# Four-layer graph network: hyperbolic attention, typed, relational and pairwise edge messages

A Trainium2 kernel in Tile, and a series of changes to it. Each change is traced through the code, then its result is given.

`sort_edges` runs twice, by `src` and by `dst`: it counts the edges of each bucket of `CH` node blocks, ranks them with VectorE scans, and scatters one record per edge into `rec_s` or `rec_d`, which were filled beforehand with location -1.0 and zeros. Each edge pass then walks batches of `BE` = 1024 records. `distances`, `typed`, `related` and `pairs` gather node rows by indirect DMA, and `attention` reloads what `distances` stored. One-hot matmuls in PSUM expand a bucket's rows or sum the messages, and every pass but `distances` adds its sums to `acc`. Node passes between them normalise rows, run TensorE matmuls, and store the next gather tables in DRAM. Pools open and close around each phase, and the recorded reads and writes of tiles and DRAM tensors order the engines. In the checked run `z.nblk` is 392 and `z.ew` is 12,896, with 8 and 32 edge types.

## The inputs

The reference program's inputs, by name, type and shape:

~~~text
x: float32 [50000, 64]
src: int32 [1650000]
dst: int32 [1650000]
edge_type_32: int32 [1650000]
edge_type_8: int32 [1650000]
edge_weight: float32 [1650000]
L0_gnn_weight: float32 [64, 64]
L1_gnn_W: float32 [8, 64, 64]
L2_gnn_basis: float32 [30, 64, 64]
L2_gnn_coeff: float32 [32, 30]
L2_gnn_self_weight: float32 [64, 64]
L2_gnn_bias: float32 [64]
L3_gnn_W: float32 [64, 128]
L3_gnn_bn_gamma: float32 [64]
L3_gnn_bn_beta: float32 [64]
L3_gnn_bn_mean: float32 [64]
L3_gnn_bn_var: float32 [64]
~~~

## The kernel

This version passes the check below.

~~~python
from contextlib import ExitStack
import concourse.bass as bass
import concourse.tile as tile
from concourse import mybir
from concourse.masks import make_identity
from concourse._compat import with_exitstack
F32 = mybir.dt.float32
I32 = mybir.dt.int32
U8 = mybir.dt.uint8
AF = mybir.ActivationFunctionType
ALU = mybir.AluOpType
AX = mybir.AxisListType
PSUM = bass.MemoryType.PSUM
DVE = mybir.EngineType.DVE
SP = mybir.EngineType.SP
P = 128
D = 64
CH = 4
TJ = 8
BE = P * TJ
UN = 4
GB = 8
SC = 208
NQ = 4
W0 = D + 3
class Sizes:
    def __init__(self, n_nodes, n_edges):
        self.n = n_nodes
        self.nblk = -(-(n_nodes + 1) // (P * GB)) * GB
        self.npad = P * self.nblk
        self.nbuk = self.nblk // CH
        self.ew = -(-n_edges // (P * SC)) * SC
        self.epad = P * self.ew
        most = (self.epad + self.nbuk * (BE - 1)) // BE
        self.nb = -(-most // (UN * NQ)) * UN * NQ
        self.tb = -(-self.nb // P)
def consts(tc, ctx, z):
    nc = tc.nc
    pool = ctx.enter_context(tc.tile_pool(name="consts", bufs=1))
    c = {}
    c["ident"] = pool.tile([P, P], F32, name="ident")
    make_identity(nc, c["ident"])
    c["iota"] = pool.tile([P, CH * P], F32, name="iota")
    nc.gpsimd.iota(c["iota"], pattern=[[1, CH * P]], base=0, channel_multiplier=0,
                   allow_small_or_imprecise_dtypes=True)
    c["part"] = pool.tile([P, 1], F32, name="part")
    nc.gpsimd.iota(c["part"], pattern=[[0, 1]], base=0, channel_multiplier=1,
                   allow_small_or_imprecise_dtypes=True)
    c["ones"] = pool.tile([P, P], F32, name="ones")
    nc.vector.memset(c["ones"], 1.0)
    c["npad"] = pool.tile([P, z.nblk], F32, name="npadm")
    nc.gpsimd.iota(c["npad"], pattern=[[1, z.nblk]], base=0, channel_multiplier=z.nblk,
                   allow_small_or_imprecise_dtypes=True)
    nc.vector.tensor_scalar(c["npad"], c["npad"], float(z.n), None, op0=ALU.is_ge)
    c["map_s"] = pool.tile([1, P * z.tb], U8, name="map_s")
    c["map_d"] = pool.tile([1, P * z.tb], U8, name="map_d")
    return c
def split_node(nc, pool, n_i, w, nblk):
    n = pool.tile([P, w], F32, name="sn_n")
    nc.vector.tensor_copy(n, n_i)
    qi = pool.tile([P, w], I32, name="sn_qi")
    nc.vector.tensor_scalar(qi, n, 1.0 / nblk, 0.5 / nblk - 0.5, op0=ALU.mult, op1=ALU.add)
    q = pool.tile([P, w], F32, name="sn_q")
    nc.vector.tensor_copy(q, qi)
    r = pool.tile([P, w], F32, name="sn_r")
    nc.vector.scalar_tensor_tensor(r, q, -float(nblk), n, op0=ALU.mult, op1=ALU.add)
    ki = pool.tile([P, w], I32, name="sn_ki")
    nc.vector.tensor_scalar(ki, r, 1.0 / CH, -0.375, op0=ALU.mult, op1=ALU.add)
    k = pool.tile([P, w], F32, name="sn_k")
    nc.vector.tensor_copy(k, ki)
    c = pool.tile([P, w], F32, name="sn_c")
    nc.vector.scalar_tensor_tensor(c, k, -float(CH), r, op0=ALU.mult, op1=ALU.add)
    return n, q, k, c
def sort_edges(tc, z, c, key, rec, nf, fill, bmap, name):
    nc = tc.nc
    EW, NBUK = z.ew, z.nbuk
    with ExitStack() as ctx:
        big = ctx.enter_context(tc.tile_pool(name=f"{name}_big", bufs=1))
        pos = big.tile([P, EW], F32, name="pos")
        with ExitStack() as ctx1:
            sp = ctx1.enter_context(tc.tile_pool(name=f"{name}_s", bufs=1))
            tp = ctx1.enter_context(tc.tile_pool(name=f"{name}_t", bufs=2))
            pp = ctx1.enter_context(tc.tile_pool(name=f"{name}_p", bufs=1, space=PSUM))
            em = sp.tile([P, 512, nf], I32, name="em")
            nc.vector.memset(em, 0)
            nc.vector.memset(em.bitcast(F32)[:, :, 0:1], -1.0)
            per = z.nb * BE // P
            for s in range(0, per, 512):
                m = min(512, per - s)
                nc.sync.dma_start(rec.rearrange("(p s) f -> p s f", p=P)[:, s:s + m, :], em[:, :m, :])
            kb = sp.tile([P, EW], U8, name="kb")
            step = 2 * SC
            for s in range(0, EW, step):
                m = min(step, EW - s)
                ni = tp.tile([P, step], I32, name="ni")
                nc.sync.dma_start(ni[:, :m], key[:, s:s + m])
                _, _, k, _ = split_node(nc, tp, ni[:, :m], m, z.nblk)
                nc.vector.tensor_copy(kb[:, s:s + m], k)
            cnt = sp.tile([P, NBUK], F32, name="cnt")
            for b in range(NBUK):
                mask = tp.tile([P, EW], U8, name="mask")
                nc.vector.tensor_scalar(mask, kb, float(b), None, op0=ALU.is_equal, op1=ALU.add,
                                        accum_out=cnt[:, b:b + 1])
            tot_p = pp.tile([P, NBUK], F32, name="tot_p")
            nc.tensor.matmul(tot_p, c["ones"], cnt, start=True, stop=True)
            before = sp.tile([P, P], F32, name="before")
            nc.vector.tensor_scalar(before, c["iota"][:, :P], c["part"], None, op0=ALU.is_gt)
            pre_p = pp.tile([P, NBUK], F32, name="pre_p")
            nc.tensor.matmul(pre_p, before, cnt, start=True, stop=True)
            nbi = sp.tile([P, NBUK], I32, name="nbi")
            nc.vector.tensor_scalar(nbi, tot_p, 1.0 / BE, (BE - 1.0) / BE - 0.5 + 0.5 / BE,
                                    op0=ALU.mult, op1=ALU.add)
            nb = sp.tile([P, NBUK], F32, name="nb")
            nc.vector.tensor_copy(nb, nbi)
            zero = sp.tile([P, NBUK], F32, name="zero")
            nc.vector.memset(zero, 0.0)
            end = sp.tile([P, NBUK], F32, name="end")
            nc.vector.tensor_tensor_scan(end, nb, zero, 0.0, op0=ALU.add, op1=ALU.add)
            base = sp.tile([P, NBUK], F32, name="base")
            nc.vector.tensor_sub(base, end, nb)
            nc.vector.tensor_scalar(base, base, float(BE), -1.0, op0=ALU.mult, op1=ALU.add)
            nc.vector.tensor_add(base, base, pre_p)
            bt = sp.tile([P, z.tb], F32, name="bt")
            nc.gpsimd.iota(bt, pattern=[[1, z.tb]], base=0, channel_multiplier=z.tb,
                           allow_small_or_imprecise_dtypes=True)
            ge = sp.tile([P, z.tb, NBUK], F32, name="ge")
            nc.vector.tensor_tensor(ge, bt[:, :, None].to_broadcast([P, z.tb, NBUK]),
                                    end[:, None, :].to_broadcast([P, z.tb, NBUK]), op=ALU.is_ge)
            bk = sp.tile([P, z.tb], F32, name="bk")
            nc.vector.tensor_reduce(bk, ge, axis=AX.X, op=ALU.add)
            bku = sp.tile([P, z.tb], U8, name="bku")
            nc.vector.tensor_scalar(bku, bk, float(NBUK - 1), None, op0=ALU.min)
            md = nc.dram_tensor(f"{name}_map", (P * z.tb,), U8, kind="Internal").ap()
            nc.sync.dma_start(md.rearrange("(p t) -> p t", p=P), bku)
            nc.sync.dma_start(bmap, md.rearrange("(o t) -> o t", o=1))
            for b in range(NBUK):
                mask = tp.tile([P, EW], U8, name="mask")
                nc.vector.tensor_scalar(mask, kb, float(b), None, op0=ALU.is_equal)
                rank = sp.tile([P, EW], F32, name="rank")
                nc.vector.tensor_tensor_scan(rank, mask, mask, base[:, b:b + 1], op0=ALU.add, op1=ALU.bypass)
                nc.vector.copy_predicated(pos, mask, rank)
        wp = ctx.enter_context(tc.tile_pool(name=f"{name}_w", bufs=2))
        with tc.For_i(0, EW, SC) as i:
            at = wp.tile([P, SC], I32, name="at")
            nc.vector.tensor_copy(at, pos[:, bass.ds(i, SC)])
            r = wp.tile([P, SC, nf], I32, name="r")
            fill(wp, i, r)
            done = []
            for j in range(SC):
                s = nc.gpsimd.indirect_dma_start(
                    out=rec, out_offset=bass.IndirectOffsetOnAxis(ap=at[:, j:j + 1], axis=0),
                    in_=r[:, j, :], in_offset=None)
                if done:
                    tc.declare_no_dep(s.ins, group=f"{name}_sc", reason="each slot is written once")
                tc.add_to_no_dep_group(f"{name}_sc", s.ins)
                done.append(s)
ONE_LESS = 0.99999988079071044921875
TINY = 1e-15
LEAST = 2.0 ** -116
def root(nc, pool, out, in_, w):
    a = pool.tile([P, w], F32, name="rt_a")
    nc.vector.tensor_scalar(a, in_, LEAST, None, op0=ALU.max)
    r = pool.tile([P, w], F32, name="rt_r")
    nc.scalar.activation(r, a, AF.Sqrt)
    t = pool.tile([P, w], F32, name="rt_t")
    nc.vector.reciprocal(t, r)
    nc.vector.tensor_mul(t, t, a)
    nc.vector.tensor_add(t, t, r)
    nc.vector.tensor_scalar(out, t, 0.5, None, op0=ALU.mult)
def over(nc, out, a, b, shape=None):
    nc.vector.reciprocal(b, b)
    nc.vector.tensor_mul(out, a, b if shape is None else wide(b, shape))
def artanh(nc, pool, out, x, w):
    xc = pool.tile([P, w], F32, name="at_x")
    nc.vector.tensor_scalar(xc, x, ONE_LESS, None, op0=ALU.min)
    side = []
    for sign in (1.0, -1.0):
        u = pool.tile([P, w], F32, name="at_u")
        nc.vector.tensor_scalar(u, xc, sign, 1.0, op0=ALU.mult, op1=ALU.add)
        eq = pool.tile([P, w], F32, name="at_e")
        nc.vector.tensor_scalar(eq, u, 1.0, None, op0=ALU.is_equal)
        ln = pool.tile([P, w], F32, name=f"at_l{len(side)}")
        nc.scalar.activation(ln, u, AF.Ln)
        nc.vector.scalar_tensor_tensor(ln, eq, sign, ln, op0=ALU.mult, op1=ALU.add)
        nc.vector.tensor_scalar(u, u, -1.0, sign, op0=ALU.add, op1=ALU.mult)
        nc.vector.tensor_add(u, u, eq)
        nc.vector.tensor_mul(ln, ln, xc)
        over(nc, ln, ln, u)
        side.append(ln)
    nc.vector.tensor_sub(out, side[0], side[1])
    nc.vector.tensor_scalar(out, out, 0.5, None, op0=ALU.mult)
def wide(t, shape):
    return t[:, :, None].to_broadcast(shape)
def sum_squares(nc, pool, out, a):
    sq = pool.tile([P, GB, D], F32, name="sq")
    nc.vector.tensor_mul(sq, a, a)
    nc.vector.tensor_reduce(out, sq, axis=AX.X, op=ALU.add)
def norm_relu(nc, pool, x):
    s = pool.tile([P, GB], F32, name="ln_s")
    nc.vector.tensor_reduce(s, x, axis=AX.X, op=ALU.add)
    nc.vector.tensor_scalar(s, s, 1.0 / D, None, op0=ALU.mult)
    xc = pool.tile([P, GB, D], F32, name="ln_x")
    nc.vector.tensor_sub(xc, x, wide(s, [P, GB, D]))
    v = pool.tile([P, GB], F32, name="ln_v")
    sum_squares(nc, pool, v, xc)
    nc.vector.tensor_scalar(v, v, 1.0 / D, 1e-5, op0=ALU.mult, op1=ALU.add)
    root(nc, pool, v, v, GB)
    nc.vector.reciprocal(v, v)
    h = pool.tile([P, GB, D], F32, name="ln_h")
    nc.vector.scalar_tensor_tensor(h, xc, 0.0, wide(v, [P, GB, D]), op0=ALU.max, op1=ALU.mult)
    return h
def turned(nc, pool, pp, c, h):
    tp = pp.tile([D, GB, P], F32, name="turn_p")
    for g in range(GB):
        nc.tensor.transpose(tp[:, g, :], h[:, g, :], c["ident"])
    t = pool.tile([D, GB, P], F32, name="turn")
    nc.scalar.activation(t, tp, AF.Copy)
    return t
def rows(ap, count, width=None):
    n = ap.shape[0] if width is None else width
    return bass.AP(tensor=ap.tensor, offset=ap.offset, ap=[[0, count], [1, n]])
def weights(tc, ctx, c, w):
    nc = tc.nc
    keep = ctx.enter_context(tc.tile_pool(name="weights", bufs=1))
    nr, nbas = w["coeff"].shape
    nrel = w["w1"].shape[0]
    o = {}
    o["w1"] = keep.tile([D, nrel, D], F32, name="w1")
    nc.sync.dma_start(o["w1"], w["w1"].rearrange("r i o -> i r o"))
    o["self"] = keep.tile([D, D], F32, name="wself")
    nc.sync.dma_start(o["self"], w["self"])
    o["bias"] = keep.tile([P, D], F32, name="bias")
    nc.sync.dma_start(o["bias"], rows(w["bias"], P))
    o["rel"] = keep.tile([D, nr, D], F32, name="wrel")
    o["w0"] = keep.tile([D, D], F32, name="w0")
    o["w3"] = keep.tile([D, 2, D], F32, name="w3")
    o["shift"] = keep.tile([P, D], F32, name="shift")
    with ExitStack() as ctx1:
        sp = ctx1.enter_context(tc.tile_pool(name="wtmp", bufs=1))
        pp = ctx1.enter_context(tc.tile_pool(name="wtmp_p", bufs=2, space=PSUM))
        ident = c["ident"]
        w0 = sp.tile([D, D], F32, name="w0r")
        nc.sync.dma_start(w0, w["w0"])
        w0_p = pp.tile([D, D], F32, name="wt_p")
        nc.tensor.transpose(w0_p, w0, ident[:D, :D])
        nc.vector.tensor_copy(o["w0"], w0_p)
        co = sp.tile([nr, nbas], F32, name="co")
        nc.sync.dma_start(co, w["coeff"])
        co_p = pp.tile([nbas, nr], F32, name="co_p")
        nc.tensor.transpose(co_p, co, ident[:nr, :nr])
        cot = sp.tile([nbas, nr], F32, name="cot")
        nc.vector.tensor_copy(cot, co_p)
        bas = sp.tile([nbas, D * D], F32, name="bas")
        nc.sync.dma_start(bas, w["basis"].rearrange("b i o -> b (i o)"))
        rel = sp.tile([nr, D * D], F32, name="rel")
        for s in range(0, D * D, 512):
            r_p = pp.tile([nr, 512], F32, name="r_p")
            nc.tensor.matmul(r_p, cot, bas[:, s:s + 512], start=True, stop=True)
            nc.vector.tensor_copy(rel[:, s:s + 512], r_p)
        rd = nc.dram_tensor("rel_weights", (nr, D, D), F32, kind="Internal").ap()
        nc.sync.dma_start(rd.rearrange("r i o -> r (i o)"), rel)
        nc.sync.dma_start(o["rel"], rd.rearrange("r i o -> i r o"))
        bn = {}
        for k in ("gamma", "beta", "mean", "var"):
            bn[k] = sp.tile([P, D], F32, name=f"bn_{k}")
            nc.sync.dma_start(bn[k], rows(w[k], P))
        inv = sp.tile([P, D], F32, name="inv")
        nc.vector.tensor_scalar(inv, bn["var"], 1e-5, None, op0=ALU.add)
        root(nc, sp, inv, inv, D)
        over(nc, inv, bn["gamma"], inv)
        nc.vector.tensor_mul(o["shift"], bn["mean"], inv)
        nc.vector.tensor_sub(o["shift"], bn["beta"], o["shift"])
        w3 = sp.tile([D, 2 * D], F32, name="w3r")
        nc.sync.dma_start(w3, w["w3"])
        half = []
        for k in range(2):
            w_p = pp.tile([D, D], F32, name="wt_p")
            nc.tensor.transpose(w_p, w3[:, k * D:(k + 1) * D], ident[:D, :D])
            t = sp.tile([D, D], F32, name=f"w3t{k}")
            nc.vector.tensor_copy(t, w_p)
            half.append(t)
        nc.vector.tensor_sub(half[0], half[0], half[1])
        for k in range(2):
            nc.vector.tensor_mul(o["w3"][:, k, :], half[k], inv[:D, :])
    return o
class Net:
    def __init__(self, tc, z, c, w, rec_s, rec_d):
        self.tc, self.nc, self.z, self.c, self.w = tc, tc.nc, z, c, w
        self.rec = {"s": rec_s, "d": rec_d}
        nr, nrel = w["rel"].shape[1], w["w1"].shape[1]
        self.nr, self.nrel = nr, nrel
        n = z.npad
        def dram(name, shape, dt=I32):
            return tc.nc.dram_tensor(name, shape, dt, kind="Internal").ap()
        self.t0 = dram("t0", (n, W0))
        self.t1 = dram("t1", (n * nrel, D))
        self.t2 = [dram(f"t2_{k}", (n * nr, D // 2)) for k in range(2)]
        self.t3p = dram("t3p", (n, D))
        self.t3q = dram("t3q", (n, D))
        self.x = dram("xbuf", (n, D), F32)
        self.eh = dram("eh", (P, z.nb * TJ), F32)
        q = z.nb // NQ
        self.got = [dram(f"got_{k}", (q, P, TJ * W0)) for k in range(NQ)]
    def by_part(self, table):
        return table.rearrange("(p b) f -> p (b f)", p=P)
    def nodes(self, name, body, ps=2):
        tc = self.tc
        with tc.tile_pool(name=f"{name}_n", bufs=2) as pool, \
                tc.tile_pool(name=f"{name}_np", bufs=ps, space=PSUM) as pp:
            with tc.For_i(0, self.z.nblk, GB) as i:
                body(i, pool, pp)
    def load_x(self, pool, src, i):
        x = pool.tile([P, GB, D], F32, name="x")
        self.nc.sync.dma_start(x.rearrange("p b f -> p (b f)"), self.by_part(src)[:, bass.ds(i * D, GB * D)])
        return x
    def store_rows(self, table, i, tile, width, count=GB):
        t = tile.rearrange("p b f -> p (b f)")
        dst = self.by_part(table)[:, bass.ds(i * width, count * width)]
        if dst.dtype == I32:
            t = t.bitcast(I32)
        self.nc.sync.dma_start(dst, t)
    def hyperbolic_nodes(self, x_in):
        nc, c, w = self.nc, self.c, self.w
        def body(i, pool, pp):
            x = self.load_x(pool, x_in, i)
            h = norm_relu(nc, pool, x)
            t = turned(nc, pool, pp, c, h)
            m_p = pp.tile([P, GB, D], F32, name="m_p")
            for g in range(GB):
                nc.tensor.matmul(m_p[:, g, :], t[:, g, :], w["w0"], start=True, stop=True)
            mx = pool.tile([P, GB, D], F32, name="mx")
            nc.scalar.activation(mx, m_p, AF.Copy)
            def norm(a, name):
                s = pool.tile([P, GB], F32, name=name)
                sum_squares(nc, pool, s, a)
                r = pool.tile([P, GB], F32, name=f"{name}_r")
                root(nc, pool, r, s, GB)
                nc.vector.tensor_scalar(r, r, TINY, None, op0=ALU.max)
                return s, r
            _, xn = norm(h, "xn")
            _, mn = norm(mx, "mn")
            f = pool.tile([P, GB], F32, name="f")
            artanh(nc, pool, f, xn, GB)
            a = pool.tile([P, GB], F32, name="ratio")
            over(nc, a, mn, xn)
            nc.vector.tensor_mul(f, f, a)
            nc.scalar.activation(f, f, AF.Tanh)
            over(nc, f, f, mn)
            row = pool.tile([P, GB, W0], F32, name="row")
            nc.vector.tensor_mul(row[:, :, :D], mx, wide(f, [P, GB, D]))
            nc.vector.tensor_scalar(row[:, :, D], c["npad"][:, bass.ds(i, GB)], -1.0, 1.0,
                                    op0=ALU.mult, op1=ALU.add)
            s2, hn = norm(row[:, :, :D], "hn")
            nc.vector.tensor_copy(row[:, :, D + 1], s2)
            s = pool.tile([P, GB], F32, name="s")
            artanh(nc, pool, s, hn, GB)
            over(nc, row[:, :, D + 2], s, hn)
            self.store_rows(self.t0, i, row, W0)
        self.nodes("n0", body)
    def attended_nodes(self, x_in, acc):
        nc, c, w = self.nc, self.c, self.w
        def body(i, pool, pp):
            x = self.load_x(pool, x_in, i)
            den = pool.tile([P, GB], F32, name="den")
            nc.vector.tensor_add(den, acc[:, bass.ds(i, GB), D], c["npad"][:, bass.ds(i, GB)])
            v = pool.tile([P, GB, D], F32, name="v")
            over(nc, v, acc[:, bass.ds(i, GB), :D], den, [P, GB, D])
            e = pool.tile([P, GB, D], F32, name="e")
            nc.vector.tensor_scalar(e, v, 0.0, None, op0=ALU.min)
            nc.scalar.activation(e, e, AF.Exp)
            nc.vector.tensor_scalar(v, v, 0.0, None, op0=ALU.max)
            nc.vector.scalar_tensor_tensor(v, e, -1.0, v, op0=ALU.add, op1=ALU.add)
            s = pool.tile([P, GB], F32, name="s")
            sum_squares(nc, pool, s, v)
            r = pool.tile([P, GB], F32, name="r")
            root(nc, pool, r, s, GB)
            un = pool.tile([P, GB], F32, name="un")
            nc.vector.tensor_scalar(un, r, TINY, None, op0=ALU.max)
            f = pool.tile([P, GB], F32, name="f")
            nc.scalar.activation(f, un, AF.Tanh)
            over(nc, f, f, un)
            nc.vector.tensor_mul(r, r, f)
            nc.vector.tensor_scalar(r, r, TINY, None, op0=ALU.max)
            nc.vector.reciprocal(r, r)
            nc.vector.tensor_scalar(r, r, 1.0 - 0.004, 1.0, op0=ALU.mult, op1=ALU.min)
            nc.vector.tensor_mul(f, f, r)
            nc.vector.tensor_mul(v, v, wide(f, [P, GB, D]))
            nc.vector.tensor_add(x, x, v)
            self.store_rows(self.x, i, x, D)
            h = norm_relu(nc, pool, x)
            t = turned(nc, pool, pp, c, h)
            width = self.nrel * D
            out = pool.tile([P, GB, width], F32, name="tab")
            for g in range(GB):
                o_p = pp.tile([P, width], F32, name="o_p")
                nc.tensor.matmul(o_p, t[:, g, :], w["w1"].rearrange("i r o -> i (r o)"), start=True, stop=True)
                if g % 2:
                    nc.vector.tensor_copy(out[:, g, :], o_p)
                else:
                    nc.scalar.activation(out[:, g, :], o_p, AF.Copy)
            self.store_rows(self.t1.rearrange("(n r) f -> n (r f)", r=self.nrel), i, out, width)
        self.nodes("n1", body)
    def relation_nodes(self, acc):
        nc, c, w = self.nc, self.c, self.w
        def body(i, pool, pp):
            x = self.load_x(pool, self.x, i)
            nc.vector.tensor_add(x, x, acc[:, bass.ds(i, GB), :D])
            h = norm_relu(nc, pool, x)
            t = turned(nc, pool, pp, c, h)
            s_p = pp.tile([P, GB, D], F32, name="s_p", bufs=1)
            for g in range(GB):
                nc.tensor.matmul(s_p[:, g, :], t[:, g, :], w["self"], start=True, stop=True)
            nc.vector.tensor_add(x, x, s_p)
            nc.vector.tensor_add(x, x, w["bias"][:, None, :].to_broadcast([P, GB, D]))
            self.store_rows(self.x, i, x, D)
            hw = D // 2
            nrc = 512 // hw
            half = GB // 2
            for g0 in range(0, GB, half):
                for k in range(2):
                    out = pool.tile([P, half, self.nr * hw], F32, name=f"tab{k}")
                    for g in range(half):
                        for r in range(0, self.nr, nrc):
                            o_p = pp.tile([P, 512], F32, name="o_p", bufs=3)
                            nc.tensor.matmul(o_p, t[:, g0 + g, :], w["rel"][:, r:r + nrc, k * hw:(k + 1) * hw],
                                             start=True, stop=True)
                            dst = out[:, g, r * hw:r * hw + 512]
                            if r:
                                nc.vector.tensor_copy(dst, o_p)
                            else:
                                nc.scalar.activation(dst, o_p, AF.Copy)
                    self.store_rows(self.t2[k].rearrange("(n r) f -> n (r f)", r=self.nr), i + g0, out,
                                    self.nr * hw, half)
        self.nodes("n2", body)
    def pair_nodes(self, acc):
        nc, c, w = self.nc, self.c, self.w
        def body(i, pool, pp):
            x = self.load_x(pool, self.x, i)
            deg = pool.tile([P, GB], F32, name="deg")
            nc.vector.tensor_scalar(deg, acc[:, bass.ds(i, GB), D], 1.0, None, op0=ALU.max)
            v = pool.tile([P, GB, D], F32, name="v")
            over(nc, v, acc[:, bass.ds(i, GB), :D], deg, [P, GB, D])
            nc.vector.tensor_add(x, x, v)
            self.store_rows(self.x, i, x, D)
            h = norm_relu(nc, pool, x)
            t = turned(nc, pool, pp, c, h)
            o_p = pp.tile([P, GB, 2, D], F32, name="o_p")
            for g in range(GB):
                nc.tensor.matmul(o_p[:, g], t[:, g, :], w["w3"], start=True, stop=True)
            a = pool.tile([P, GB, D], F32, name="a")
            nc.vector.tensor_add(a, o_p[:, :, 0, :], w["shift"][:, None, :].to_broadcast([P, GB, D]))
            b = pool.tile([P, GB, D], F32, name="b")
            nc.scalar.activation(b, o_p[:, :, 1, :], AF.Copy)
            self.store_rows(self.t3p, i, a, D)
            self.store_rows(self.t3q, i, b, D)
        self.nodes("n3", body)
    def last_nodes(self, acc, out):
        nc = self.nc
        def body(i, pool, pp):
            x = self.load_x(pool, self.x, i)
            nc.vector.tensor_add(x, x, acc[:, bass.ds(i, GB), :D])
            self.store_rows(out, i, x, D)
        self.nodes("n4", body)
    def load_rec(self, pool, which, t):
        rec = self.rec[which]
        nf = rec.shape[1]
        r = pool.tile([P, UN, TJ * nf], I32, name="rec")
        src = rec.rearrange("(t p j) f -> p t (j f)", p=P, j=TJ)
        self.nc.sync.dma_start(r, src[:, bass.ds(t, UN), :])
        return r.rearrange("p u (j f) -> p u j f", f=nf)
    def bucket(self, which, t, engine):
        return self.nc.values_load(self.c["map_" + which][0:1, bass.ds(t, 1)], engines=[engine],
                                   min_val=0, max_val=self.z.nbuk - 1)
    def gather(self, out, table, idx):
        self.nc.gpsimd.indirect_dma_start(
            out=out, out_offset=None, in_=table,
            in_offset=bass.IndirectOffsetOnAxis(ap=idx, axis=0))
    def spread(self, pool, pp, table, width, bk, loc, ex, cols):
        nc, c = self.nc, self.c
        hb = pool.tile([P, CH, width], I32, name="hb")
        nc.sync.dma_start(hb.rearrange("p c f -> p (c f)"),
                          self.by_part(table)[:, bass.ds(bk * (CH * width), CH * width)])
        hf = hb.bitcast(F32)
        lr = pp.tile([P, TJ, P], F32, name="lr")
        for j in range(TJ):
            nc.tensor.transpose(lr[:, j, :], loc[:, j:j + 1].to_broadcast([P, P]), c["ident"])
        oht = pool.tile([P, CH, TJ, P], F32, name="oht")
        for k in range(CH):
            nc.vector.tensor_scalar(oht[:, k], lr, float(k * P), c["part"], op0=ALU.subtract, op1=ALU.is_equal)
        for j in range(TJ):
            for k in range(CH):
                nc.tensor.matmul(ex[:, j, :cols], oht[:, k, j, :], hf[:, k, :cols],
                                 start=(k == 0), stop=(k == CH - 1))
    def collect(self, pool, pp, acc, bk, loc, val, weight=None):
        nc, c = self.nc, self.c
        width = val.shape[2]
        ohs = []
        for j in range(TJ):
            oh = pool.tile([P, CH * P], F32, name="oh", bufs=2 * TJ)
            if weight is None:
                nc.vector.tensor_scalar(oh, c["iota"], loc[:, j:j + 1], None, op0=ALU.is_equal)
            else:
                nc.vector.tensor_scalar(oh, c["iota"], loc[:, j:j + 1], weight[:, j:j + 1],
                                        op0=ALU.is_equal, op1=ALU.mult)
            ohs.append(oh)
        s_p = pp.tile([P, CH, width], F32, name="s_p")
        for k in range(CH):
            for j in range(TJ):
                nc.tensor.matmul(s_p[:, k, :], ohs[j][:, k * P:(k + 1) * P], val[:, j, :],
                                 start=(j == 0), stop=(j == TJ - 1))
        a = acc[:, bass.ds(bk * CH, CH), :width]
        nc.vector.tensor_add(a, a, s_p)
    def distances(self):
        tc, nc, z, c = self.tc, self.nc, self.z, self.c
        q = z.nb // NQ
        w = q * TJ
        coef = self.keep.tile([P, 1], F32, name="coef")
        with ExitStack() as ctx:
            kp = ctx.enter_context(tc.tile_pool(name="d_k", bufs=1))
            ss = kp.tile([P, NQ * UN], F32, name="ss")
            for part in range(NQ):
                with ExitStack() as ctx1:
                    ap = ctx1.enter_context(tc.tile_pool(name=f"d_a{part}", bufs=1))
                    pool = ctx1.enter_context(tc.tile_pool(name=f"d_s{part}", bufs=2))
                    pp = ctx1.enter_context(tc.tile_pool(name=f"d_p{part}", bufs=2, space=PSUM))
                    xy, x2, y2, va = (ap.tile([P, w], F32, name=n) for n in ("xy", "x2", "y2", "va"))
                    with tc.For_i(0, q, UN) as i:
                        rec = self.load_rec(pool, "s", i + part * q)
                        for k in range(UN):
                            bk = self.bucket("s", i + (part * q + k), SP)
                            g = pool.tile([P, TJ, W0], I32, name="g", bufs=4)
                            for j in range(TJ):
                                self.gather(g[:, j, :], self.t0, rec[:, k, j, 1:2])
                            ex = pp.tile([P, TJ, P], F32, name="ex")
                            self.spread(pool, pp, self.t0, W0, bk, rec[:, k, :, 0].bitcast(F32), ex, D + 2)
                            gf = g.bitcast(F32)
                            at = bass.ds((i + k) * TJ, TJ)
                            pr = pool.tile([P, TJ, D], F32, name="pr")
                            nc.vector.tensor_mul(pr, ex[:, :, :D], gf[:, :, :D])
                            nc.vector.tensor_reduce(xy[:, at], pr, axis=AX.X, op=ALU.add)
                            nc.scalar.activation(va[:, at], ex[:, :, D], AF.Copy)
                            nc.scalar.activation(x2[:, at], ex[:, :, D + 1], AF.Copy)
                            nc.scalar.activation(y2[:, at], gf[:, :, D + 1], AF.Copy)
                            nc.vector.tensor_mul(gf[:, :, :D], gf[:, :, :D],
                                                 wide(gf[:, :, D + 2], [P, TJ, D]))
                            nc.sync.dma_start(
                                self.got[part].rearrange("t p w -> p t w")[:, bass.ds(i + k, 1), :],
                                g.rearrange("p j w -> p (j w)")[:, None, :])
                    step = w // UN
                    for s in range(UN):
                        sl = slice(s * step, (s + 1) * step)
                        def new(name):
                            return pool.tile([P, step], F32, name=name)
                        c2, a, b, den, t1, t2 = (new(n) for n in ("c2", "a", "b", "den", "t1", "t2"))
                        nc.vector.tensor_scalar(c2, xy[:, sl], -2.0, 1.0, op0=ALU.mult, op1=ALU.add)
                        nc.vector.tensor_add(a, c2, y2[:, sl])
                        nc.vector.tensor_scalar(b, x2[:, sl], -1.0, 1.0, op0=ALU.mult, op1=ALU.add)
                        nc.vector.tensor_mul(den, x2[:, sl], y2[:, sl])
                        nc.vector.tensor_add(den, den, c2)
                        nc.vector.tensor_scalar(den, den, TINY, None, op0=ALU.max)
                        nc.vector.tensor_mul(t1, a, x2[:, sl])
                        nc.vector.tensor_mul(t2, b, xy[:, sl])
                        nc.vector.scalar_tensor_tensor(t1, t2, -2.0, t1, op0=ALU.mult, op1=ALU.add)
                        nc.vector.tensor_mul(t1, t1, a)
                        nc.vector.tensor_mul(t2, b, y2[:, sl])
                        nc.vector.tensor_mul(t2, t2, b)
                        nc.vector.tensor_add(t1, t1, t2)
                        root(nc, pool, t2, t1, step)
                        nc.vector.scalar_tensor_tensor(t2, t1, 0.0, t2, op0=ALU.is_gt, op1=ALU.mult)
                        over(nc, t2, t2, den)
                        nc.vector.tensor_scalar(t2, t2, ONE_LESS, None, op0=ALU.min)
                        nc.vector.tensor_scalar(a, t2, 1.0, None, op0=ALU.add)
                        nc.vector.tensor_scalar(b, t2, -1.0, 1.0, op0=ALU.mult, op1=ALU.add)
                        nc.scalar.activation(a, a, AF.Ln)
                        nc.scalar.activation(b, b, AF.Ln)
                        nc.vector.tensor_sub(a, a, b)
                        nc.vector.tensor_mul(a, a, a)
                        nc.vector.tensor_scalar(a, a, 1.0, None, op0=ALU.add)
                        over(nc, a, va[:, sl], a)
                        nc.sync.dma_start(self.eh[:, part * w + s * step:part * w + (s + 1) * step], a)
                        col = part * UN + s
                        nc.vector.scalar_tensor_tensor(b, a, 1.0, a, op0=ALU.mult, op1=ALU.mult,
                                                       accum_out=ss[:, col:col + 1])
            with tc.tile_pool(name="d_e", bufs=1) as pool, tc.tile_pool(name="d_ep", bufs=1, space=PSUM) as pp:
                s1 = pool.tile([P, 1], F32, name="s1")
                nc.vector.tensor_reduce(s1, ss, axis=AX.X, op=ALU.add)
                n_p = pp.tile([P, 1], F32, name="n_p")
                nc.tensor.matmul(n_p, c["ones"], s1, start=True, stop=True)
                n = pool.tile([P, 1], F32, name="n")
                root(nc, pool, n, n_p, 1)
                nc.vector.tensor_scalar(n, n, TINY, None, op0=ALU.max)
                artanh(nc, pool, coef, n, 1)
                over(nc, coef, coef, n)
        return coef
    def attention(self, acc, coef):
        tc, nc, z = self.tc, self.nc, self.z
        q = z.nb // NQ
        w = q * TJ
        with ExitStack() as ctx:
            ep = ctx.enter_context(tc.tile_pool(name="a_e", bufs=1))
            pool = ctx.enter_context(tc.tile_pool(name="a_s", bufs=2))
            pp = ctx.enter_context(tc.tile_pool(name="a_p", bufs=2, space=PSUM))
            for part in range(NQ):
                ee = ep.tile([P, w], F32, name="ee")
                nc.sync.dma_start(ee, self.eh[:, part * w:(part + 1) * w])
                nc.vector.tensor_scalar(ee, ee, coef, None, op0=ALU.mult)
                nc.vector.scalar_tensor_tensor(ee, ee, 0.2, ee, op0=ALU.mult, op1=ALU.max)
                nc.scalar.activation(ee, ee, AF.Exp, scale=-1.0)
                with tc.For_i(0, q, UN) as i:
                    rec = self.load_rec(pool, "s", i + part * q)
                    g = pool.tile([P, UN, TJ * W0], I32, name="g")
                    nc.sync.dma_start(g, self.got[part].rearrange("t p w -> p t w")[:, bass.ds(i, UN), :])
                    gf = g.bitcast(F32).rearrange("p u (j w) -> p u j w", j=TJ)
                    wt = pool.tile([P, UN, TJ], F32, name="wt")
                    nc.vector.tensor_copy(wt.rearrange("p u j -> p (u j)"), ee[:, bass.ds(i * TJ, UN * TJ)])
                    for k in range(UN):
                        bk = self.bucket("s", i + (part * q + k), DVE)
                        self.collect(pool, pp, acc, bk, rec[:, k, :, 0].bitcast(F32),
                                     gf[:, k, :, :D + 1], wt[:, k, :])
    def typed(self, acc):
        tc = self.tc
        with tc.tile_pool(name="t_s", bufs=2) as pool, tc.tile_pool(name="t_p", bufs=2, space=PSUM) as pp:
            with tc.For_i(0, self.z.nb, UN) as i:
                rec = self.load_rec(pool, "d", i)
                for k in range(UN):
                    bk = self.bucket("d", i + k, DVE)
                    g = pool.tile([P, TJ, D], I32, name="g", bufs=4)
                    for j in range(TJ):
                        self.gather(g[:, j, :], self.t1, rec[:, k, j, 1:2])
                    rf = rec.bitcast(F32)
                    self.collect(pool, pp, acc, bk, rf[:, k, :, 0], g.bitcast(F32), rf[:, k, :, 3])
    def related(self, acc):
        tc, nc = self.tc, self.nc
        hw = D // 2
        with tc.tile_pool(name="r_s", bufs=2) as pool, tc.tile_pool(name="r_p", bufs=2, space=PSUM) as pp:
            with tc.For_i(0, self.z.nb, UN) as i:
                rec = self.load_rec(pool, "d", i)
                for k in range(UN):
                    bk = self.bucket("d", i + k, DVE)
                    g = pool.tile([P, TJ, D + 1], I32, name="g", bufs=4)
                    gf = g.bitcast(F32)
                    nc.vector.memset(gf[:, :, D:D + 1], 1.0)
                    for j in range(TJ):
                        for a in range(2):
                            self.gather(g[:, j, a * hw:(a + 1) * hw], self.t2[a], rec[:, k, j, 2:3])
                    self.collect(pool, pp, acc, bk, rec[:, k, :, 0].bitcast(F32), gf)
    def pairs(self, acc):
        tc, nc = self.tc, self.nc
        with tc.tile_pool(name="p_s", bufs=2) as pool, tc.tile_pool(name="p_p", bufs=2, space=PSUM) as pp:
            with tc.For_i(0, self.z.nb, UN) as i:
                rec = self.load_rec(pool, "s", i)
                for k in range(UN):
                    bk = self.bucket("s", i + k, SP)
                    bkd = self.bucket("s", i + k, DVE)
                    loc = rec[:, k, :, 0].bitcast(F32)
                    g = pool.tile([P, TJ, D], I32, name="g", bufs=4)
                    for j in range(TJ):
                        self.gather(g[:, j, :], self.t3q, rec[:, k, j, 1:2])
                    ex = pp.tile([P, TJ, D], F32, name="ex", bufs=1)
                    self.spread(pool, pp, self.t3p, D, bk, loc, ex, D)
                    m = pool.tile([P, TJ, D], F32, name="m")
                    nc.vector.tensor_add(m, ex, g.bitcast(F32))
                    nc.scalar.activation(m, m, AF.Silu)
                    self.collect(pool, pp, acc, bkd, loc, m)
@with_exitstack
def tile_gnn(ctx: ExitStack, tc, n_nodes, n_edges, x, src, dst, type32, type8, weight,
             w0, w1, basis, coeff, w_self, bias, w3, gamma, beta, mean, var, out):
    nc = tc.nc
    z = Sizes(n_nodes, n_edges)
    c = consts(tc, ctx, z)
    rec_s = nc.dram_tensor("rec_s", (z.nb * BE, 2), I32, kind="Internal").ap()
    rec_d = nc.dram_tensor("rec_d", (z.nb * BE, 4), I32, kind="Internal").ap()
    nrel, nr = w1.shape[0], coeff.shape[0]
    def load(pool, a, i, name, dt=I32):
        t = pool.tile([P, SC], dt, name=name)
        nc.sync.dma_start(t, a[:, bass.ds(i, SC)])
        return t
    def place(r, q, cc):
        nc.vector.scalar_tensor_tensor(r.bitcast(F32)[:, :, 0], cc, float(P), q, op0=ALU.mult, op1=ALU.add)
    def fill_s(pool, i, r):
        _, q, _, cc = split_node(nc, pool, load(pool, src, i, "own"), SC, z.nblk)
        place(r, q, cc)
        nc.vector.tensor_copy(r[:, :, 1], load(pool, dst, i, "other"))
    def fill_d(pool, i, r):
        _, q, _, cc = split_node(nc, pool, load(pool, dst, i, "own"), SC, z.nblk)
        place(r, q, cc)
        other = pool.tile([P, SC], F32, name="otherf")
        nc.vector.tensor_copy(other, load(pool, src, i, "other"))
        nc.vector.scalar_tensor_tensor(r[:, :, 1], other, float(nrel), load(pool, type8, i, "t8"),
                                       op0=ALU.mult, op1=ALU.add)
        nc.vector.scalar_tensor_tensor(r[:, :, 2], other, float(nr), load(pool, type32, i, "t32"),
                                       op0=ALU.mult, op1=ALU.add)
        nc.vector.tensor_copy(r.bitcast(F32)[:, :, 3], load(pool, weight, i, "w", F32))
    sort_edges(tc, z, c, src, rec_s, 2, fill_s, c["map_s"], "ss")
    sort_edges(tc, z, c, dst, rec_d, 4, fill_d, c["map_d"], "sd")
    w = weights(tc, ctx, c, dict(w0=w0, w1=w1, basis=basis, coeff=coeff, self=w_self, bias=bias,
                                 w3=w3, gamma=gamma, beta=beta, mean=mean, var=var))
    net = Net(tc, z, c, w, rec_s, rec_d)
    net.keep = ctx.enter_context(tc.tile_pool(name="keep", bufs=1))
    net.hyperbolic_nodes(x)
    coef = net.distances()
    acc_pool = ctx.enter_context(tc.tile_pool(name="acc", bufs=1))
    acc = acc_pool.tile([P, z.nblk, D + 1], F32, name="acc")
    def clear():
        nc.vector.memset(acc, 0.0)
    clear()
    net.attention(acc, coef)
    net.attended_nodes(x, acc)
    clear()
    net.typed(acc)
    net.relation_nodes(acc)
    clear()
    net.related(acc)
    net.pair_nodes(acc)
    clear()
    net.pairs(acc)
    net.last_nodes(acc, out)
def kernel(**inputs):
    import numpy as _np
    import concourse.bacc as _bacc
    from concourse.bass_utils import run_bass_kernel_spmd as _run
    a = {k: _np.asarray(v) for k, v in inputs.items()}
    n, e = a["x"].shape[0], a["src"].shape[0]
    z = Sizes(n, e)
    def edges(v, empty):
        return _np.concatenate([v, _np.full(z.epad - e, empty, v.dtype)]).reshape(P, z.ew)
    given = {
        "x": _np.concatenate([a["x"], _np.zeros((z.npad - n, D), a["x"].dtype)]),
        "src": edges(a["src"], z.npad - 1), "dst": edges(a["dst"], z.npad - 1),
        "edge_type_32": edges(a["edge_type_32"], 0), "edge_type_8": edges(a["edge_type_8"], 0),
        "edge_weight": edges(a["edge_weight"], 0),
    }
    for k in ("L0_gnn_weight", "L1_gnn_W", "L2_gnn_basis", "L2_gnn_coeff", "L2_gnn_self_weight", "L2_gnn_bias",
              "L3_gnn_W", "L3_gnn_bn_gamma", "L3_gnn_bn_beta", "L3_gnn_bn_mean", "L3_gnn_bn_var"):
        given[k] = a[k]
    nc = _bacc.Bacc("TRN2", target_bir_lowering=False, num_devices=1)
    arrays, args = {}, []
    for k, v in given.items():
        v = _np.ascontiguousarray(v)
        arrays[f"in_{k}_dram"] = v
        args.append(nc.dram_tensor(f"in_{k}_dram", v.shape, mybir.dt.from_np(v.dtype), kind="ExternalInput").ap())
    args.append(nc.dram_tensor("out_0_dram", (z.npad, D), F32, kind="ExternalOutput").ap())
    with tile.TileContext(nc) as tc:
        tile_gnn(tc, n, e, *args)
    r = _run(nc, [arrays], core_ids=[0])
    return r.results[0]["out_0_dram"][:n]
~~~

## The check

Each version is built for the chip and then run in the instruction-level simulator with its race detector on. The run must end, and the outputs must be finite and agree with the reference within bounds. A version can fail by a data race (a PSUM bank conflict among them), a semaphore race, a deadlock, NaN or inf, wrong values, a read of memory that it has not written, or a refusal by the build. The simulator fills memory that was never written with NaN and refuses most reads of bytes that still belong to an earlier tile. Tile gives a tile its slot at its first write; tiles of one tag take their slots in the order in which the code first writes them, while other ready work may be reordered; a deadlock over slots is found when the kernel is built.

## Change 1, to the kernel above

~~~diff
--- before.py
+++ after.py
@@ -15,7 +15,7 @@
 SP = mybir.EngineType.SP
 P = 128
 D = 64
-CH = 4
+CH = 2
 TJ = 8
 BE = P * TJ
 UN = 4
@@ -89,7 +89,7 @@
                 m = min(512, per - s)
                 nc.sync.dma_start(rec.rearrange("(p s) f -> p s f", p=P)[:, s:s + m, :], em[:, :m, :])
             kb = sp.tile([P, EW], U8, name="kb")
-            step = 2 * SC
+            step = 4 * SC
             for s in range(0, EW, step):
                 m = min(step, EW - s)
                 ni = tp.tile([P, step], I32, name="ni")
~~~

The change halves CH from 4 to 2, so each bucket spans fewer node blocks, and doubles the chunk width step in sort_edges to 4 * SC. Two things are to be checked: whether the tiles of sort_edges, with the wider split_node tiles and the larger ge, fit in SBUF together, and whether split_node and the U8 tiles kb and bku give every node its right bucket at this CH.

With `z.nblk` at 392 and `CH` at 2, `z.nbuk` is 196, `z.nb` is 1,808 and `z.tb` is 15, so `ge` takes 15 × 196 × 4 = 11,760 bytes per partition. The rows `cnt`, `nbi`, `nb`, `zero`, `end` and `base` take 4,704, `em` 4,096, `kb` 12,896, `before` 512, `rank` and `pos` 51,584 each, and the constants 7,460: 144,596 bytes. `tp` has two slots per name. `ni` and the seven `split_node` tiles at 832 columns take 8 × 3,328 × 2 = 53,248, and `mask` takes 25,792, together 79,040. The Trainium skill's page "SBUF — State Buffer" gives about 208 KiB, 212,992 bytes. The sum is 223,636, so `tp` of the first `sort_edges` call does not fit.

In `split_node`, `1.0 / CH` and `-0.375` turn remainders 2k and 2k + 1 into k - 0.375 and k + 0.125, which both round to k. The largest bucket, 195, fits the 8-bit `kb` and `bku`. The buckets are right, but the build has no space for the pool that computes them.

Verdict: the build refuses it.

Result: the version was refused by the build.

~~~text
ValueError: Not enough space for pool "ss_t" with 77.1875 kb per partition, max_allocated=0 in MemoryType.SB. There was 66.34375 kb per partition left
  Pool allocated at kernel.py:82
  line 744, in kernel: tile_gnn(tc, n, e, *args)
~~~

## Change 2, to the kernel above

~~~diff
--- before.py
+++ after.py
@@ -15,12 +15,12 @@
 SP = mybir.EngineType.SP
 P = 128
 D = 64
-CH = 4
+CH = 2
 TJ = 8
 BE = P * TJ
 UN = 4
 GB = 8
-SC = 208
+SC = 104
 NQ = 4
 W0 = D + 3
 class Sizes:
@@ -54,6 +54,8 @@
     nc.vector.tensor_scalar(c["npad"], c["npad"], float(z.n), None, op0=ALU.is_ge)
     c["map_s"] = pool.tile([1, P * z.tb], U8, name="map_s")
     c["map_d"] = pool.tile([1, P * z.tb], U8, name="map_d")
+    c["num_s"] = pool.tile([1, 1 + NQ], I32, name="num_s")
+    c["num_d"] = pool.tile([1, 1 + NQ], I32, name="num_d")
     return c
 def split_node(nc, pool, n_i, w, nblk):
     n = pool.tile([P, w], F32, name="sn_n")
@@ -71,7 +73,7 @@
     c = pool.tile([P, w], F32, name="sn_c")
     nc.vector.scalar_tensor_tensor(c, k, -float(CH), r, op0=ALU.mult, op1=ALU.add)
     return n, q, k, c
-def sort_edges(tc, z, c, key, rec, nf, fill, bmap, name):
+def sort_edges(tc, z, c, key, rec, nf, fill, bmap, num, name):
     nc = tc.nc
     EW, NBUK = z.ew, z.nbuk
     with ExitStack() as ctx:
@@ -89,7 +91,7 @@
                 m = min(512, per - s)
                 nc.sync.dma_start(rec.rearrange("(p s) f -> p s f", p=P)[:, s:s + m, :], em[:, :m, :])
             kb = sp.tile([P, EW], U8, name="kb")
-            step = 2 * SC
+            step = 4 * SC
             for s in range(0, EW, step):
                 m = min(step, EW - s)
                 ni = tp.tile([P, step], I32, name="ni")
@@ -120,6 +122,14 @@
             nc.vector.tensor_sub(base, end, nb)
             nc.vector.tensor_scalar(base, base, float(BE), -1.0, op0=ALU.mult, op1=ALU.add)
             nc.vector.tensor_add(base, base, pre_p)
+            used = sp.tile([1, 1 + NQ], F32, name="used")
+            nc.vector.tensor_copy(used[:, 0:1], end[0:1, NBUK - 1:NBUK])
+            q = z.nb // NQ
+            for k in range(NQ):
+                nc.vector.tensor_scalar(used[:, 1 + k:2 + k], used[:, 0:1], -float(k * q), 0.0,
+                                        op0=ALU.add, op1=ALU.max)
+                nc.vector.tensor_scalar(used[:, 1 + k:2 + k], used[:, 1 + k:2 + k], float(q), None, op0=ALU.min)
+            nc.vector.tensor_copy(num, used)
             bt = sp.tile([P, z.tb], F32, name="bt")
             nc.gpsimd.iota(bt, pattern=[[1, z.tb]], base=0, channel_multiplier=z.tb,
                            allow_small_or_imprecise_dtypes=True)
@@ -471,6 +481,11 @@
     def bucket(self, which, t, engine):
         return self.nc.values_load(self.c["map_" + which][0:1, bass.ds(t, 1)], engines=[engine],
                                    min_val=0, max_val=self.z.nbuk - 1)
+    def batches(self, which, part=None):
+        k = 0 if part is None else 1 + part
+        most = self.z.nb if part is None else self.z.nb // NQ
+        end = self.nc.values_load(self.c["num_" + which][0:1, k:k + 1], min_val=0, max_val=most)
+        return self.tc.For_i(0, end, UN)
     def gather(self, out, table, idx):
         self.nc.gpsimd.indirect_dma_start(
             out=out, out_offset=None, in_=table,
@@ -524,7 +539,9 @@
                     pool = ctx1.enter_context(tc.tile_pool(name=f"d_s{part}", bufs=2))
                     pp = ctx1.enter_context(tc.tile_pool(name=f"d_p{part}", bufs=2, space=PSUM))
                     xy, x2, y2, va = (ap.tile([P, w], F32, name=n) for n in ("xy", "x2", "y2", "va"))
-                    with tc.For_i(0, q, UN) as i:
+                    for t in (xy, x2, y2, va):
+                        nc.vector.memset(t, 0.0)
+                    with self.batches("s", part) as i:
                         rec = self.load_rec(pool, "s", i + part * q)
                         for k in range(UN):
                             bk = self.bucket("s", i + (part * q + k), SP)
@@ -606,7 +623,7 @@
                 nc.vector.tensor_scalar(ee, ee, coef, None, op0=ALU.mult)
                 nc.vector.scalar_tensor_tensor(ee, ee, 0.2, ee, op0=ALU.mult, op1=ALU.max)
                 nc.scalar.activation(ee, ee, AF.Exp, scale=-1.0)
-                with tc.For_i(0, q, UN) as i:
+                with self.batches("s", part) as i:
                     rec = self.load_rec(pool, "s", i + part * q)
                     g = pool.tile([P, UN, TJ * W0], I32, name="g")
                     nc.sync.dma_start(g, self.got[part].rearrange("t p w -> p t w")[:, bass.ds(i, UN), :])
@@ -620,7 +637,7 @@
     def typed(self, acc):
         tc = self.tc
         with tc.tile_pool(name="t_s", bufs=2) as pool, tc.tile_pool(name="t_p", bufs=2, space=PSUM) as pp:
-            with tc.For_i(0, self.z.nb, UN) as i:
+            with self.batches("d") as i:
                 rec = self.load_rec(pool, "d", i)
                 for k in range(UN):
                     bk = self.bucket("d", i + k, DVE)
@@ -633,7 +650,7 @@
         tc, nc = self.tc, self.nc
         hw = D // 2
         with tc.tile_pool(name="r_s", bufs=2) as pool, tc.tile_pool(name="r_p", bufs=2, space=PSUM) as pp:
-            with tc.For_i(0, self.z.nb, UN) as i:
+            with self.batches("d") as i:
                 rec = self.load_rec(pool, "d", i)
                 for k in range(UN):
                     bk = self.bucket("d", i + k, DVE)
@@ -647,7 +664,7 @@
     def pairs(self, acc):
         tc, nc = self.tc, self.nc
         with tc.tile_pool(name="p_s", bufs=2) as pool, tc.tile_pool(name="p_p", bufs=2, space=PSUM) as pp:
-            with tc.For_i(0, self.z.nb, UN) as i:
+            with self.batches("s") as i:
                 rec = self.load_rec(pool, "s", i)
                 for k in range(UN):
                     bk = self.bucket("s", i + k, SP)
@@ -691,8 +708,8 @@
         nc.vector.scalar_tensor_tensor(r[:, :, 2], other, float(nr), load(pool, type32, i, "t32"),
                                        op0=ALU.mult, op1=ALU.add)
         nc.vector.tensor_copy(r.bitcast(F32)[:, :, 3], load(pool, weight, i, "w", F32))
-    sort_edges(tc, z, c, src, rec_s, 2, fill_s, c["map_s"], "ss")
-    sort_edges(tc, z, c, dst, rec_d, 4, fill_d, c["map_d"], "sd")
+    sort_edges(tc, z, c, src, rec_s, 2, fill_s, c["map_s"], c["num_s"], "ss")
+    sort_edges(tc, z, c, dst, rec_d, 4, fill_d, c["map_d"], c["num_d"], "sd")
     w = weights(tc, ctx, c, dict(w0=w0, w1=w1, basis=basis, coeff=coeff, self=w_self, bias=bias,
                                  w3=w3, gamma=gamma, beta=beta, mean=mean, var=var))
     net = Net(tc, z, c, w, rec_s, rec_d)
~~~

The change halves CH and SC, keeps the sort's chunk width, and bounds the batch loops by counts computed in sort_edges and kept in num_s and num_d. Two things are to be checked: whether the counts in num_s and num_d make the loops cover every used batch of each part, and whether every column of xy, x2, y2 and va that the loop skips holds a harmless value.

`end` is the running sum of `nb`, equal on all partitions because `c["ones"]` sums `cnt` into every row. So `end[0:1, NBUK - 1:NBUK]` is the used count U, and `base` packs the buckets into batches 0 to U - 1 without gaps. Entry 0 of `num` is U, and entry 1 + k is U - k·q held between 0 and q. `z.nb` is a multiple of `UN * NQ` = 16, so q is a multiple of 4. `For_i(0, end, UN)` covers every used batch, and a partial last trip adds at most three, still inside the part. Their records hold location -1.0 and index 0, and -1.0 matches no column of `c["iota"]`.

Four memsets zero `xy`, `x2`, `y2` and `va` before each loop. In a skipped column `c2`, `a`, `b` and `den` become 1 and `t1` 0; `root` clamps its input to `LEAST`, and `ALU.is_gt` makes `t2` 0. Both logarithms are 0, the divisor is 1, and `eh` and `ss` receive 0. `attention` uses the same counts, so it loads only stored batches of `got`.

Verdict: it passes the check.

Result: the version passed the check.

## Change 3, on top of change 2

~~~diff
--- before.py
+++ after.py
@@ -623,7 +623,7 @@
                 nc.vector.tensor_scalar(ee, ee, coef, None, op0=ALU.mult)
                 nc.vector.scalar_tensor_tensor(ee, ee, 0.2, ee, op0=ALU.mult, op1=ALU.max)
                 nc.scalar.activation(ee, ee, AF.Exp, scale=-1.0)
-                with self.batches("s", part) as i:
+                with tc.For_i(0, q, UN) as i:
                     rec = self.load_rec(pool, "s", i + part * q)
                     g = pool.tile([P, UN, TJ * W0], I32, name="g")
                     nc.sync.dma_start(g, self.got[part].rearrange("t p w -> p t w")[:, bass.ds(i, UN), :])
@@ -637,7 +637,7 @@
     def typed(self, acc):
         tc = self.tc
         with tc.tile_pool(name="t_s", bufs=2) as pool, tc.tile_pool(name="t_p", bufs=2, space=PSUM) as pp:
-            with self.batches("d") as i:
+            with tc.For_i(0, self.z.nb, UN) as i:
                 rec = self.load_rec(pool, "d", i)
                 for k in range(UN):
                     bk = self.bucket("d", i + k, DVE)
~~~

The change returns the batch loops of attention and typed to fixed trip counts, while distances, related and pairs keep the counts from num_s and num_d. Two things are to be checked: whether every batch of got that attention loads has been written by distances, and whether the rec_d and map_d entries past the used batches make typed add nothing to acc.

The store to `self.got[part]` in `distances` is its only writer, and that loop, `with self.batches("s", part) as i:`, stops at the used count rounded up to four. With 196 buckets `z.nb` is 1,808 and q is 452. `most` grants every bucket 1,023 empty slots, so the used count comes within one trip of 1,808 only if nearly every bucket ends one edge into a fresh batch. Ordinary counts leave half of each last batch empty, about 98 batches unused. The edges fill about 1,600 batches, above 3 × 452 = 1,356, so parts 0 to 2 are complete and the tail of part 3 is never stored. `attention` now makes 113 trips per part and loads that tail into `g`: a read of memory never written. Zero one-hot columns do not absorb it, since zero times NaN is NaN.

`typed` runs later and is harmless there. `em` gave every `rec_d` row location -1.0, index 0 and weight 0, `bku` is capped at 195, and row 0 of `t1` is written, so it adds zero to `acc`. The load in `attention` ends the run.

Verdict: it reads memory that it has not written, or goes out of bounds.

Result: the version read memory that it had not written, or went out of bounds.

~~~text
RuntimeError: Attempt to read data for DRAM tensor got_3 accessed memory that's uninitialized
~~~

## Change 4, to the kernel above

~~~diff
--- before.py
+++ after.py
@@ -699,8 +699,7 @@
     net.keep = ctx.enter_context(tc.tile_pool(name="keep", bufs=1))
     net.hyperbolic_nodes(x)
     coef = net.distances()
-    acc_pool = ctx.enter_context(tc.tile_pool(name="acc", bufs=1))
-    acc = acc_pool.tile([P, z.nblk, D + 1], F32, name="acc")
+    acc = net.keep.tile([P, z.nblk, D + 1], F32, name="acc")
     def clear():
         nc.vector.memset(acc, 0.0)
     clear()
~~~

The change allocates acc from the existing pool keep, which also holds coef, in place of a pool of its own opened after distances. Two things are to be checked: whether SBUF has room for keep with acc in it beside the pools that hyperbolic_nodes and distances open, and whether acc and coef occupy separate slots of keep, so that clear() leaves coef intact.

`net.keep` is entered before `net.hyperbolic_nodes(x)` and stays open until `ctx` closes, so the space of every tile named in it is held through `distances`, wherever the `tile` call stands. `acc` takes 392 × 65 × 4 = 101,920 bytes per partition. The node pool of `hyperbolic_nodes` still fits beside it.

In `distances`, `z.nb` is 1,712, q is 428 and `w` is 3,424, so `xy`, `x2`, `y2` and `va` take 4 × 13,696 = 54,784. The next pool holds two slots each of `oht` (16,384), `hb` (1,072), `pr` (2,048), `rec` (256) and nine 856-column tiles, `c2` to `t2` plus three of `root` (30,816), and four `g` slots of 2,144: 109,728 bytes. The three sums make 266,432, before constants and weights. The Trainium skill's page "SBUF — State Buffer" gives about 208 KiB, 212,992 bytes, so `d_s{part}` of part 0 has no room.

`coef` and `acc` have different names, hence separate slots, and `clear()` writes only `acc`. `coef` would stay intact, but the build stops at that pool.

Verdict: the build refuses it.

Result: the version was refused by the build.

~~~text
ValueError: Not enough space for pool "d_s0" with 107.1875 kb per partition, max_allocated=0 in MemoryType.SB. There was 35.15625 kb per partition left
  Pool allocated at kernel.py:524
  line 743, in kernel: tile_gnn(tc, n, e, *args)
~~~

## Change 5, on top of change 2

~~~diff
--- before.py
+++ after.py
@@ -539,9 +539,7 @@
                     pool = ctx1.enter_context(tc.tile_pool(name=f"d_s{part}", bufs=2))
                     pp = ctx1.enter_context(tc.tile_pool(name=f"d_p{part}", bufs=2, space=PSUM))
                     xy, x2, y2, va = (ap.tile([P, w], F32, name=n) for n in ("xy", "x2", "y2", "va"))
-                    for t in (xy, x2, y2, va):
-                        nc.vector.memset(t, 0.0)
-                    with self.batches("s", part) as i:
+                    with tc.For_i(0, q, UN) as i:
                         rec = self.load_rec(pool, "s", i + part * q)
                         for k in range(UN):
                             bk = self.bucket("s", i + (part * q + k), SP)
~~~

The change gives the loop in distances its fixed trip count q again and removes the memsets of xy, x2, y2 and va. Two things are to be checked: whether the loop writes every column of xy, x2, y2 and va that the later arithmetic reads, and whether batches past the used count, through rec_s and map_s, yield finite values and zeros in va.

`z.nb` is rounded up to a multiple of `UN * NQ` = 16, so with 196 buckets it is 1,808 and q is 452. The loop makes 113 trips of four batches, and each batch writes eight columns at `bass.ds((i + k) * TJ, TJ)` in all four tiles. That is 452 × 8 = 3,616 = `w` columns, so the four slices of `step` columns read only written data.

Past the used count, `em` has left location -1.0 and index 0 in `rec_s`, and `bku` is capped at bucket 195. The gather fetches row 0 of `t0`, and `hb` a bucket of `t0`; `hyperbolic_nodes` wrote all `z.npad` rows. In `spread`, -1 and -129 equal no value 0 to 127 of `c["part"]`, so `oht` and `ex` are zero. Then `xy`, `x2` and `va` are 0 and `y2` is row 0's finite squared norm. `den` is 1, `t2` is capped at `ONE_LESS`, both logarithms are finite, and the divisor is at least 1, so `eh` and `ss` receive 0. `attention`, bounded by its counts, reads a subset of the stored `got`.

Verdict: it passes the check.

Result: the version passed the check.

## Change 6, on top of change 2

~~~diff
--- before.py
+++ after.py
@@ -650,7 +650,7 @@
         tc, nc = self.tc, self.nc
         hw = D // 2
         with tc.tile_pool(name="r_s", bufs=2) as pool, tc.tile_pool(name="r_p", bufs=2, space=PSUM) as pp:
-            with self.batches("d") as i:
+            with tc.For_i(0, self.z.nb, UN) as i:
                 rec = self.load_rec(pool, "d", i)
                 for k in range(UN):
                     bk = self.bucket("d", i + k, DVE)
~~~

The change returns the loop in related to the fixed trip count z.nb, while the other loops keep the counts from num_s and num_d. Two things are to be checked: whether rec_d and map_d hold valid indices and buckets for the batches past the used count, and whether the rows gathered from t2 for those batches are finite and add nothing to acc, its degree column included.

`sort_edges` writes `em` over all `z.nb * BE` rows of `rec_d` before it scatters the edges. A row past the used batches therefore holds location -1.0 and 0 in its three other fields. `bk` counts all 196 bucket ends for such a batch, and `ALU.min` with `NBUK - 1` makes the map entry 195, within `max_val`. `z.nb` is 1,808, so the loop makes 452 trips, and `map_d` has 128 × 15 = 1,920 entries. Every record load and bucket lookup stays in range and reads written data.

The index in field 2 is 0, so both gathers fetch row 0 of `self.t2[0]` and `self.t2[1]`. `relation_nodes`, called before `related`, stores every node's rows in both tables, so the values are finite, and the memset puts 1.0 in column `D`. In `collect`, `oh` compares `c["iota"]`, 0 to 255, with -1.0 and is zero everywhere. The matmuls multiply zero by finite values and by 1.0, so `s_p` is zero in all 65 columns. Bucket 195 of `acc` gains nothing, and its degree count stays as the used batches left it.

Verdict: it passes the check.

Result: the version passed the check.
